# A change to a kernel

A Trainium2 kernel in raw Bass. Each change is traced through the code before it is run; then its result is given, and at the end why.

## The inputs

From the reference program:

~~~python
kernel_name = 'mk_conv_seq_d4_conv_nhwc128_f08b39'
~~~

The reference program's inputs, by name, type and shape:

~~~text
x: float32 [4, 64, 64, 128]
L0_conv_W1: float32 [3, 3, 128, 128]
L0_conv_b1: float32 [128]
L0_conv_W2: float32 [3, 3, 128, 256]
L0_conv_b2: float32 [256]
L0_conv_Wq: float32 [128, 4]
L0_conv_bq: float32 [4]
L0_conv_Wk: float32 [128, 4]
L0_conv_bk: float32 [4]
L0_conv_Wv: float32 [128, 16]
L0_conv_bv: float32 [16]
L0_conv_W3: float32 [128, 128]
L0_conv_b3: float32 [128]
L1_conv_gamma: float32 [1]
L2_conv_W_left: float32 [128, 128]
L2_conv_b_left: float32 [128]
L2_conv_W_right: float32 [128, 128]
L2_conv_b_right: float32 [128]
L2_conv_W_gate: float32 [128, 128]
L2_conv_b_gate: float32 [128]
L2_conv_W_eq: float32 [128, 128]
L2_conv_b_eq: float32 [128]
L2_conv_W_out: float32 [128, 128]
L2_conv_b_out: float32 [128]
L2_conv_ln_scale: float32 [128]
L2_conv_ln_bias: float32 [128]
L3_conv_gamma: float32 [1]
~~~

## The kernel

This version passes the check below. Parts that the changes do not touch are left out, as marked.

~~~python
import numpy as np
import concourse.bass as bass
from concourse import mybir
from contextlib import ExitStack
F32 = mybir.dt.float32
F32R = mybir.dt.float32r
BF16 = mybir.dt.bfloat16
ALU = mybir.AluOpType
ACT = mybir.ActivationFunctionType
AX = mybir.AxisListType
B, H, W, C = 4, 64, 64, 128
N = H * W
P = 128
DQK, DV, HEADS = 4, 16, 8
CHUNK = 512
CHUNKS = N // CHUNK
NG = B * CHUNKS
ROWS = CHUNK // W
TILES = CHUNK // P
TAPS = 9
STEPS = 3 * TAPS
HP, WP = H + 2, W + 2
IMG = HP * WP
NEG = -1e10
EPS_L = 1e-5
R = 2
GROUPS = 8
H2G = 4
NPOS = N // 2
# ... lines 30 to 36 stand in the diff
    return 0 <= g < NG
def lc(g):
    return g % CHUNKS
def pairs(g):
# ... lines 41 to 46 stand in the diff
    return range(n * (u - first) // (STEPS - first), n * (u - first + 1) // (STEPS - first))
def needs_below(g):
    return g + 1 if lc(g) < CHUNKS - 1 else g
MIRRORED = {(1, 0), (0, 2), (1, 2), (0, 3), (1, 3), (3, 2)}
KEPT = {(0, 1): 0, (2, 0): 1, (2, 1): 2, (3, 0): 3, (3, 1): 0, (2, 3): 0}
# ... lines 52 to 72 left out
PAIR = {item: 2 * (n % 2) for n, item in enumerate(ORDER)}
BEFORE = {item: ORDER[n - 2] if n >= 2 else None for n, item in enumerate(ORDER)}
def build_program(nc, x, W1, b1, W2, b2, Wq, bq, Wk, bk, Wv, bv, W3, b3, gamma1,
                  Wleft, bleft, Wright, bright, Wgate, bgate, Weq, beq, Wout, bout, ln_scale, ln_bias, gamma3, out):
    y0 = nc.dram_tensor("after_layer0", (B, H, W, C), F32, kind="Internal").ap()
    ctx = ExitStack()
    with ctx:
# ... lines 80 to 88 left out
        NB = 16
        bias = keep("bias", [P, NB])
        B1, B2A, B2B, QB, KB, BL, BG, BR, BO, G1, G3, BE, MQ, MQB, MK, MKB = range(NB)
        ln_s, ln_b = keep("ln_s", [P, C]), keep("ln_b", [P, C])
        zsum = keep("zsum", [P, 3, KT])
# ... lines 94 to 113 stand in the diff
            mpart = sa("mpart", [P, TILES, CHUNKS])
# ... lines 115 to 149 stand in the diff
        QTh, QTl = [t.rearrange("p (k i) -> p k i", i=2 * P) for t in (TH, TL)]
        Ph = pg[:, 0:2 * IHALF].rearrange("p (a n) -> p a n", a=2)
        Pl = pg[:, 2 * IHALF:4 * IHALF].rearrange("p (a n) -> p a n", a=2)
        Gh = pg[:, 0:2 * CHUNK].rearrange("p (a n) -> p a n", a=2)
        Gl = pg[:, 2 * CHUNK:4 * CHUNK].rearrange("p (a n) -> p a n", a=2)
        stash = res[:, 0:NPOS].rearrange("p (q n) -> p q n", n=CHUNK)
# ... lines 156 to 162 left out
        bA, bB, bC, bS, bT, bP = 0, 1, 2, 3, 5, 7
# ... lines 164 to 168 left out
        out_sent = sem("out_sent")
        xt_loaded = [sem(f"xt_loaded{i}") for i in range(2)]
# ... lines 171 to 178 left out
        S = {n: sem(n) for n in names_a + names_b}
        x_loaded = [sem(f"x_loaded{i}") for i in range(4)]
        xres_loaded = [sem(f"xres_loaded{i}") for i in range(4)]
        y0_stored = [sem(f"y0_stored{i}") for i in range(4)]
# ... lines 183 to 186 left out
        W3S = flat[:, TAPS * 2 * C + 6 * C:TAPS * 2 * C + 14 * C].rearrange("p (h o) -> p h o", o=C)
        weq = obuf[:, 3, 3, :]
        def image(plane, g):
            return plane[:, 1 + lc(g) * ROWS:1 + (lc(g) + 1) * ROWS, 1:1 + W]
        def rows(t):
            return t.rearrange("p (r w) -> p r w", w=W)
# ... lines 193 to 202 stand in the diff
            n = 0
            def load(dst, src):
                nonlocal n
                sp.dma_start(dst, src).then_inc(w_loaded, 16)
                n += 16
            def load_x(g):
                if g >= 4:
                    sp.wait_ge(S["x_transposed"], g - 3)
                sp.dma_start(xin[:, g % 4], pixels(x, g)).then_inc(x_loaded[g % 4], 16)
            def load_residual(g):
                if g >= 4:
                    sp.wait_ge(y0_stored[g % 4], 16 * (g // 4))
                else:
                    sp.wait_ge(dve_set, DVE_SET)
                sp.dma_start(obuf[:, g % 4], pixels(x, g)).then_inc(xres_loaded[g % 4], 16)
# ... lines 218 to 225 stand in the diff
            load(wqk[:, 0], Wq)
            load(wqk[:, 1], Wk)
            load(bqk[:, 0], bcast(bq, P, DQK))
            load(bqk[:, 1], bcast(bk, P, DQK))
            for q in range(4):
                load(W3S[q * G32:q * G32 + DV], W3.rearrange("(h d) o -> d h o", d=DV))
# ... lines 232 to 239 left out
            load(bias[:, B2A:B2A + 1], b2[0:C].rearrange("(c o) -> c o", o=1))
            load(bias[:, B2B:B2B + 1], b2[C:2 * C].rearrange("(c o) -> c o", o=1))
            load(bias[:, G1:G1 + 1], bcast(gamma1, P, 1))
            load(bias[:, G3:G3 + 1], bcast(gamma3, P, 1))
            load(bv_rep[:], bass.AP(tensor=bv.tensor, offset=bv.offset, ap=[[0, P], [0, TILES], [1, DV]]))
            load(b3_rep[:], bcast(b3, P, C))
# ... lines 246 to 254 stand in the diff
                    load_residual(s)
                if chunk_ok(s - 3):
# ... lines 257 to 270 stand in the diff
                    sp.wait_ge(S["x_pool"], 8 * b + 4 + g + 1)
                    sp.wait_ge(S["x_dve"], 8 * b + 4 + g + 1)
                    for r1 in range(R):
# ... lines 274 to 279 stand in the diff
        def _(pe):
            mm, tr = nc.tensor.matmul, nc.tensor.transpose
            def three(o, wh, wl, xh, xl, start, stop):
                mm(o, wh, xh, start=start, stop=False)
                mm(o, wh, xl, start=False, stop=False)
                return mm(o, wl, xh, start=False, stop=stop)
            def spread(o, v):
                for k in range(TILES):
                    last = tr(o[:, k * P:(k + 1) * P], v[:, k:k + 1].to_broadcast([P, P]), ident[:])
                return last
            def transpose_x(g):
                pe.wait_ge(x_loaded[g % 4], 16 * (g // 4 + 1))
                if g > 4:
                    pe.wait_ge(S["c1_ready"], g - 2)
                bank = xt_bank.get(g, bA)
                for t in range(TILES):
                    last = tr(psum[:, bank, t * P:(t + 1) * P], xin[:, g % 4, t, :], ident[:])
                last.then_inc(S["x_transposed"], 1)
            def conv1_tap(g, tap):
                bank = c1_bank.get(g, bA)
# ... lines 300 to 307 left out
                last = three(psum[:, bank, :], w1h[:, tap, :], w1l[:, tap, :],
# ... lines 309 to 311 left out
            def conv2_tap(g, tap, gate):
                bank = bB if gate else bC
# ... lines 314 to 324 left out
                last = three(psum[:, bank, :], w2h[:, tap, o:o + C], w2l[:, tap, o:o + C],
# ... lines 326 to 335 left out
            def project_values(g):
                if g >= 1:
                    pe.wait_ge(S["s_drained"], pairs_before(g))
                for t in range(TILES):
                    last = mm(psum[:, bS, t * G32:(t + 1) * G32], c3[:, t * P:(t + 1) * P], wv32[:], start=True, stop=True)
                last.then_inc(S["v_mm"], 1)
            def transpose_c3(g):
                pe.wait_ge(S["k_ready"], g + 1)
                for t in range(TILES):
                    last = tr(psum[:, bC, t * P:(t + 1) * P], c3[:, t * P:(t + 1) * P], ident[:])
                last.then_inc(S["ct_mm"], 1)
            def max_rows(g):
                pe.wait_ge(S["m_ready"], g + 1)
                pe.wait_ge(S["v_ready"], min(g + 2, NG))
                pe.wait_ge(S["s_drained"], pairs_before(g + 1))
                for t in range(TILES):
                    last = tr(psum[:, bS, t * P:(t + 1) * P], mstat[:, t, :], ident[:])
                last.then_inc(S["m_mm"], 1)
# ... lines 354 to 398 stand in the diff
                    pe.wait_ge(S["att_l"], g)
                e = pairs_before(g) + 2 * n
                pe.wait_ge(S["exp_done"], e + 2)
                key = g - lc(g) + n
                for q in range(4):
                    last = mm(psum[q * G32:(q + 1) * G32, bP, :], vaug[:, (key % VSLOTS) * TILES + q, :], prob[:, (e + q // 2) % 4, q % 2, :],
                              start=n == 0, stop=n == lc(g), tile_position=(0, q * G32))
                last.then_inc(S["pv_done"], 1)
            def attention_out(g):
                s = g + 3
                pe.wait_ge(S["att_l"], g + 1)
                if s < NG:
# ... lines 411 to 417 stand in the diff
                    ts_ = slice(t * P, (t + 1) * P)
                    mm(o, atth[:, ts_], mxh[:], start=True, stop=False)
                    mm(o, attl[:, ts_], mxh[:], start=False, stop=False)
# ... lines 421 to 433 stand in the diff
            for s in range(NG + 3):
                cm, ce, cy = s - 1, s - 2, s - 3
                for u in range(STEPS):
                    if u == 1 and chunk_ok(cy):
                        attend(cy, lc(cy))
                    if u == 2 and chunk_ok(ce):
                        max_rows(ce)
                    if u == 3 and s + 5 < NG:
# ... lines 442 to 466 stand in the diff
                    pe.wait_ge(S["p_ready"], 2 * KT * y + i + 1)
                elif kind == "qt":
                    pe.wait_ge(S["qtl_ready"], 8 * y + 2 * i + 2)
                elif kind == "rd":
                    pe.wait_ge(S["xn_ready"], 8 * (y + 1))
                elif kind == "z" and i == 0:
# ... lines 473 to 481 left out
            def positions(y, kk, bank):
                if y % 2 == 0:
                    pe.wait_ge(xt_loaded[y // 2 % 2], 32 * (y // 4 + 1))
                else:
                    pe.wait_ge(S["ln_ready"], GROUPS * (y // 2) + kk + 1)
                for k in range(2):
                    for r2 in range(R):
                        last = tr(psum[:, bank, (2 * k + r2) * P:(2 * k + r2 + 1) * P],
                                  xtv(y // 2)[:, r2, (2 * kk + k) * P:(2 * kk + k + 1) * P], ident[:])
                last.then_inc(S["qt_mm"], 1)
# ... lines 492 to 530 left out
            def energy(y, ih, j):
# ... lines 532 to 535 left out
                for q in range(2):
                    J, Q = j // TILES, 2 * ih + q
                    if (J, Q) in MIRRORED:
                        src_half, src_last = J // 2, TILES * Q + TILES - 1
                        pe.wait_ge(S["kept_done"], kept_before(y, src_half, src_last + 1))
                        for t in range(TILES):
                            last = tr(psum[:, pair + q, t * P:(t + 1) * P], store[KEPT[Q, J]][t][:, (j % TILES) * P:(j % TILES + 1) * P], ident[:])
                        continue
                    i0 = ih * IHALF + q * CHUNK
                    for r in range(R):
                        last = three(psum[:, pair + q, :], XNH[:, r, j * P:(j + 1) * P], XNL[:, r, j * P:(j + 1) * P],
                                     XNH[:, r, i0:i0 + CHUNK], XNL[:, r, i0:i0 + CHUNK], r == 0, r == 1)
                last.then_inc(S["e_mm"], 1)
            def apply(y, ih, j):
# ... lines 550 to 552 left out
                if j == 0 and ih == 0 and y % 2 == 1:
                    pe.wait_ge(S["z2_ready"], GROUPS * (y // 2 + 1))
                    pe.wait_ge(S["ot_ready"], GROUPS * (y // 2 + 1))
# ... lines 556 to 560 left out
                for r2 in range(R):
                    for q in range(2):
                        i0 = q * CHUNK
# ... lines 564 to 578 stand in the diff
                pair_transposed(y, 3)
                for s in range(GROUPS + 3):
                    if s < GROUPS:
                        p_ = slice(s * CHUNK, (s + 1) * CHUNK)
                        pair = pair_free(("lg", y, s))
                        pe.wait_ge(S["p_sum"], GROUPS * b + s + 1)
# ... lines 585 to 599 left out
                    if 0 <= f < GROUPS:
# ... lines 601 to 604 left out
                        for h in range(H2G):
                            last = tr(psum[:, 5, h * P:(h + 1) * P], oT[:, f % 2, h * P:(h + 1) * P], ident[:])
                        last.then_inc(S["ot_mm"], 1)
                    kk = s - 5
# ... lines 609 to 615 left out
        def _(act):
            a = nc.scalar.activation
            def elu_exp(g):
                act.wait_ge(S["elu_min"], g + 1)
                e = elu_at(g)
                a(e, e, ACT.Exp).then_inc(S["elu_exp"], 1)
            def elu_at(g):
                return {2: th[:, :], 3: ah[:, :], 4: c3[:, :]}.get(g, ebuf[:, g % 2, :]) if g < 5 else ebuf[:, g % 2, :]
            def elu_high(g):
                act.wait_ge(S["elu_read"], g + 1)
                a(image(xeh, g), rows(elu_at(g)), ACT.Copy).then_inc(S["xeh_ready"], 1)
            def c1_high(g):
                act.wait_ge(S["c1_mm"], g + 1)
                a(image(c1h, g), rows(psum[:, c1_bank.get(g, bA), :]), ACT.Identity, bias=bias[:, B1:B1 + 1]).then_inc(S["c1h_ready"], 1)
            def exp_pair(g, i):
                e = pairs_before(g) + i
# ... lines 632 to 645 stand in the diff
            a(sqh[:], sq[:, 0:5, :], ACT.Copy).then_inc(act_set, 1)
            a(mxh[:, 0:C], sq[:, 5, :], ACT.Copy).then_inc(act_set, 1)
            a(mxh[:, C:MC], densel[:], ACT.Copy).then_inc(act_set, 1)
# ... lines 649 to 651 left out
            for s in range(NG + 3):
                ce, cy = s - 2, s - 3
                for u in range(STEPS):
                    if u == 0 and s + 2 < NG:
                        c1_high(s + 2)
                    if u == 3 and chunk_ok(cy):
                        act.wait_ge(S["pv_done"], pairs_before(cy + 1) // 2)
                        if cy >= 1:
                            act.wait_ge(S["mh_mm"], cy)
                        a(atth[:], psum[:, bP, :], ACT.Copy).then_inc(S["att_h"], 1)
                    if u == 5 and s + 5 < NG:
# ... lines 663 to 670 stand in the diff
                            act.wait_ge(S["gate_mm"], s + 1)
                            if s == 0:
                                act.wait_ge(S["xe_ready"], 5)
                            a(th[:], psum[:, bB, :], ACT.Tanh, scale=0.5, bias=bias[:, B2B:B2B + 1]).then_inc(S["th_ready"], 1)
                        if u == 18:
                            act.wait_ge(S["value_mm"], s + 1)
                            a(ah[:], psum[:, bC, :], ACT.Identity, scale=0.5, bias=bias[:, B2A:B2A + 1]).then_inc(S["ah_ready"], 1)
# ... lines 678 to 680 left out
                        if u == 25:
                            act.wait_ge(S["qk_mm"], s + 1)
# ... lines 683 to 691 stand in the diff
                a(QTh[:, 2 * kk:2 * kk + 2, :], src, ACT.Copy).then_inc(S["qth_ready"], 1)
                for k in range(2):
                    n = 16 * y + 2 * kk + k
                    if n >= 4:
                        act.wait_ge(S["sq_ready"], n - 3)
                    a(square[:, n % 4], src[:, k], ACT.Square, accum_out=d2[:, 2 * kk + k:2 * kk + k + 1]).then_inc(S["sq_ready"], 1)
# ... lines 698 to 705 left out
            def spatial_layer(y):
                for ih in range(2):
                    for j in range(KT):
# ... lines 709 to 713 left out
                            act.wait_ge(S["kept_done"], kept_before(*tile_of(n - 1)))
# ... lines 715 to 735 left out
                        elif kind == "pt" and y % 2 == 0:
# ... lines 737 to 739 left out
                        for q in range(2):
                            a(stash[:, q], psum[:, 4 + q, :], ACT.Copy).then_inc(S["stash_act"], 1)
# ... lines 742 to 753 stand in the diff
                pair_high(y, 3)
                act.wait_ge(S["rs_mm"], b + 1)
                for r in range(R):
                    a(rs2[:, :, r], psum[:, 4, 0:H], ACT.Identity, scale=0.5, bias=bias[:, BR:BR + 1]).then_inc(S["rs_ready"], 1)
                for s in range(GROUPS + 3):
                    if s < GROUPS:
                        act.wait_ge(S["gt_mm"], GROUPS * b + s + 1)
# ... lines 761 to 775 left out
                    kk = s - 5
# ... lines 777 to 781 left out
        def _(dve):
            tt, ts, stt = nc.vector.tensor_tensor, nc.vector.tensor_scalar, nc.vector.scalar_tensor_tensor
            red = nc.vector.tensor_reduce
            def elu_at(g):
                return {2: th[:, :], 3: ah[:, :], 4: c3[:, :]}.get(g, ebuf[:, g % 2, :]) if g < 5 else ebuf[:, g % 2, :]
            def elu_min(g):
                dve.wait_ge(S["x_transposed"], g + 1)
                if g >= 5:
                    dve.wait_ge(S["xe_ready"], g - 1)
                ts(elu_at(g), psum[:, xt_bank.get(g, bA), :], 0.0, None, ALU.min).then_inc(S["elu_min"], 1)
            def elu(g):
                dve.wait_ge(S["elu_exp"], g + 1)
                e = elu_at(g)
                stt(e, e, -1.0, psum[:, xt_bank.get(g, bA), :], ALU.add, ALU.max).then_inc(S["elu_read"], 1)
            def c1_low(g):
# ... lines 797 to 808 stand in the diff
            dve.wait_ge(pool_set, POOL_SET)
            for w_, col, k in ((0, QB, 0.25), (1, KB, 1.0)):
                wide = sq[:, w_, :].rearrange("p (g c) -> p g c", c=G32)[:, :, 2:18].rearrange("p g (i d) -> p g i d", d=DQK)
                for i in range(4):
                    ts(wide[:, :, i, :], wqk[:, w_].unsqueeze(1).to_broadcast([P, 4, DQK]), k, None, ALU.mult).then_inc(dve_set, 1)
                sel = rowsel[:, :, 2:18].rearrange("p g (i d) -> p g i d", d=DQK)
                for g in range(4):
                    tt(seltmp[:, 4 * g:4 * g + 4, :], sel[:, g], bqk[:, w_].unsqueeze(1).to_broadcast([P, 4, DQK]), ALU.mult).then_inc(dve_set, 1)
# ... lines 817 to 841 left out
            for s in range(NG + 3):
                cm, ce, cy = s - 1, s - 2, s - 3
                for u in range(STEPS):
# ... lines 845 to 851 left out
                    if u == 4 and chunk_ok(cy):
                        dve.wait_ge(S["att_h"], cy + 1)
                        tt(attl[:], psum[:, bP, :], atth[:].bitcast(F32), ALU.subtract).then_inc(S["att_l"], 1)
                    if u == 5 and chunk_ok(cm):
                        dve.wait_ge(S["ct_mm"], cm + 1)
                        dve.wait_ge(S["xb_ready"], cm + 1)
                        o_ = obuf[:, cm % 4].rearrange("p t c -> p (t c)")
# ... lines 859 to 885 stand in the diff
                            dve.wait_ge(S["ah_ready"], s + 1)
                            if s >= 1:
# ... lines 888 to 891 left out
                            stt(c3[:], th[:], 1.0, ah[:], ALU.add, ALU.mult).then_inc(S["c3_ready"], 1)
                        if u == 26:
                            dve.wait_ge(S["tq_ready"], s + 1)
                            if s >= 3:
# ... lines 896 to 904 stand in the diff
                        dve.wait_ge(S["pv_done"], pairs_before(s - 2) // 2)
# ... lines 906 to 911 stand in the diff
                    dve.wait_ge(S["max_step"], 3 * cm + 1)
                    ts(mneg[:, 1, :], mneg[:, 0, :], -1.0, 1e9, ALU.mult, ALU.min).then_inc(S["max_step"], 1)
                    dve.wait_ge(S["max_step"], 3 * cm + 2)
                    nc.vector.tensor_copy(mnegh[:], mneg[:, 1, :]).then_inc(S["max_step"], 1)
                    dve.wait_ge(S["max_step"], 3 * cm + 3)
# ... lines 917 to 921 left out
            def positions_low(y, kk, bank):
                dve.wait_ge(S["qth_ready"], 8 * y + kk + 1)
                dve.wait_ge(S["sq_ready"], 16 * y + 2 * kk + 2)
                tt(QTl[:, 2 * kk:2 * kk + 2, :], psum[:, bank, :].rearrange("p (k i) -> p k i", k=2),
                   QTh[:, 2 * kk:2 * kk + 2, :].bitcast(F32), ALU.subtract).then_inc(S["qtl_ready"], 1)
# ... lines 927 to 946 left out
            def pair_low(y, i):
                for g in (2 * i, 2 * i + 1):
                    dve.wait_ge(S["pth_ready"], 4 * y + g + 1)
                    gs = slice(g * CHUNK, (g + 1) * CHUNK)
                    src = psum[:, PAIR[("pt", y, i)] + g % 2, :]
                    tt(TL[:, gs], src, TH[:, gs].bitcast(F32), ALU.subtract)
                    red(rpart[:, g, :], src.rearrange("p (h c r) -> p c h r", h=H2G, r=R), AX.XY, ALU.add).then_inc(S["p_sum"], 1)
            def spatial_layer(y, gcol):
# ... lines 955 to 987 left out
                for q in range(2, 4):
                    dve.wait_ge(S["zrow_copied"], 2 * y + q - 1)
                    for r2 in range(R):
                        tt(scaled[:, 2 * r2 + q - 2], psum[:, 4 + 2 * r2 + q - 2, :], zrow[:, q - 2], ALU.mult).then_inc(S["scaled_ready"], 1)
# ... lines 992 to 1004 stand in the diff
                pair_low(y, 3)
                dve.wait_ge(S["p_sum"], GROUPS * (b + 1))
                red(rsum[:], rpart[:, :, :].rearrange("p g c -> p c g"), AX.X, ALU.add).then_inc(S["rs_ready"], 1)
                rs_row = bcast_mid(rs2, H2G)
                dve.wait_ge(S["rs_ready"], 3 * b + 3)
                for s in range(GROUPS + 3):
# ... lines 1011 to 1022 left out
                    kk = s - 5
# ... lines 1024 to 1026 left out
                    if 0 <= f < GROUPS:
# ... lines 1028 to 1032 left out
                        for h in range(H2G):
                            ins = nc.vector.bn_stats(st[:, f % 2, h, :], z[:, h * C:(h + 1) * C])
# ... lines 1035 to 1038 left out
                        for h in range(H2G):
                            ins = nc.vector.bn_aggr(mv[:, f % 2, h, :], st[:, f % 2, h, :])
# ... lines 1041 to 1049 left out
        def _(gp):
# ... lines 1051 to 1112 left out
            def normalised_low(y, q0):
                for q in (q0, q0 + 1):
                    gp.wait_ge(S["xnh_ready"], 8 * y + 2 * q + 1)
                    xs = slice(q * CHUNK, (q + 1) * CHUNK)
                    tt(XNL[:, 0, xs], xn[:, 2 * q % 4], XNH[:, 0, xs].bitcast(F32), ALU.subtract).then_inc(S["xnl_pool"], 1)
            def spatial_layer(y):
                for ih in range(2):
                    for j in range(KT):
                        n = 2 * KT * y + KT * ih + j
                        for q in range(2):
                            if (j // TILES, 2 * ih + q) in KEPT:
                                gp.wait_ge(S["p_ready"], n + 1)
                                nc.gpsimd.tensor_copy(store[KEPT[j // TILES, 2 * ih + q]][j % TILES],
                                                      pexp[:, j % 2, q * CHUNK:(q + 1) * CHUNK]).then_inc(S["kept_done"], 1)
                        if (ih, j) == (0, 3):
                            inverse_norm(y, 1)
                        if (ih, j) == (0, 5):
                            normalised_low(y, 2)
# ... lines 1131 to 1134 left out
                add_rows(y, 3)
            def add_rows(y, q):
                gp.wait_ge(S["scaled_ready"], 8 * y + 2 * q + 1)
# ... lines 1138 to 1145 stand in the diff
                inverse_norm(y, 0)
                normalised_low(y, 0)
                spatial_layer(y)
                for s in range(GROUPS + 4):
                    f = s - 1
                    if 0 <= f < GROUPS:
                        n = GROUPS * b + f
                        gp.wait_ge(S["gh_ready"], n + 1)
# ... lines 1154 to 1180 left out
OUT_SENT = 4 * R * 16
# ... lines 1182 to 1204 left out
~~~

## The check

Each version is built for the chip and then run in the instruction-level simulator with its race detector on. The run must end, and the outputs must be finite and agree with the reference within bounds. A version can fail by a data race, a semaphore race, a deadlock, NaN or inf, wrong values, a read of memory that it has not written, or a refusal by the build. The simulator fills memory that was never written with NaN and refuses most reads of bytes that still belong to an earlier tile.

## Change 1, to the kernel above

~~~diff
--- before.py
+++ after.py
@@ -30,7 +30,7 @@
 KT = NPOS // P
 IHALF = NPOS // 2
 G32 = 32
-KSLOTS = 5
+KSLOTS = 10
 VSLOTS = 10
 MC = C + 2
 def chunk_ok(g):
@@ -41,6 +41,12 @@
     return 2 * (lc(g) + 1)
 def pairs_before(g):
     return sum(pairs(i) for i in range(max(0, g)))
+def units(s):
+    return max([pairs(g) for g in (s - 1, s - 2) if chunk_ok(g)], default=0)
+def max_bank(g, i):
+    return 0 if g == NG - 1 and i % 2 else 3
+def exp_bank(g, i):
+    return 3 if g == NG - 1 and i % 2 else 5
 def share(n, u, first):
     if u < first:
         return range(0)
@@ -94,20 +100,31 @@
         with ExitStack() as one:
             def sa(name, shape, dt=F32):
                 return one.enter_context(nc.sbuf_tensor(name, shape, dt))
+            planes = sa("planes", [P, 4 * IMG + 8], F32R)
+            xeh, xel, c1h, c1l = [planes[:, i * IMG:(i + 1) * IMG].rearrange("p (r c) -> p r c", c=WP) for i in range(4)]
             w1h, w1l = sa("w1h", [P, TAPS, C], F32R), sa("w1l", [P, TAPS, C], F32R)
             w2h, w2l = sa("w2h", [P, TAPS, 2 * C], F32R), sa("w2l", [P, TAPS, 2 * C], F32R)
-            planes = sa("planes", [P, 4 * IMG + 8], F32R)
-            xeh, xel, c1h, c1l = [planes[:, i * IMG:(i + 1) * IMG].rearrange("p (r c) -> p r c", c=WP) for i in range(4)]
-            kop = sa("kop", [P, KSLOTS, CHUNK], F32R)
-            qop = sa("qop", [P, 3, CHUNK], F32R)
-            tq, tk = sa("tq", [P, CHUNK], F32R), sa("tk", [P, CHUNK], F32R)
-            vaug = sa("vaug", [P, VSLOTS * TILES, G32])
-            prob = sa("prob", [P, 4, 2, CHUNK])
             xin = sa("xin", [P, 4, TILES, C])
-            obuf = sa("obuf", [P, 4, TILES, C])
             ebuf = sa("ebuf_a", [P, 2, CHUNK])
             th, ah, c3 = sa("th", [P, CHUNK]), sa("ah", [P, CHUNK]), sa("c3", [P, CHUNK])
             c3h, c3l = sa("c3h", [P, CHUNK], F32R), sa("c3l", [P, CHUNK], F32R)
+            tq, tk = sa("tq", [P, CHUNK], F32R), sa("tk", [P, CHUNK], F32R)
+            identb = sa("identb", [P, P], BF16)
+            mask_q = sa("mask_q", [P, 2 * P], BF16)
+            mask_k = sa("mask_k", [P, CHUNK + 3 * P], BF16)
+            rowsel = sa("rowsel", [P, 4, G32])
+            seltmp = sa("seltmp", [P, 16, DQK])
+            wv32 = sa("wv32", [P, G32])
+            wqk = sa("wqk", [P, 2, DQK])
+            bqk = sa("bqk", [P, 2, DQK])
+            densel = sa("densel", [P, 2])
+            bv_rep = sa("bv_rep", [P, TILES, DV])
+            b3_rep = sa("b3_rep", [P, C])
+            kop = sa("kop", [P, KSLOTS, CHUNK], F32R)
+            qop = sa("qop", [P, 3, CHUNK], F32R)
+            vaug = sa("vaug", [P, VSLOTS * TILES, G32])
+            prob = sa("prob", [P, 4, 2, CHUNK])
+            obuf = sa("obuf", [P, 4, TILES, C])
             atth, attl = sa("atth", [P, CHUNK], F32R), sa("attl", [P, CHUNK], F32R)
             mxh, mxl = sa("mxh", [P, MC], F32R), sa("mxl", [P, MC], F32R)
             mstat = sa("mstat", [P, TILES, P])
@@ -115,35 +132,24 @@
             mneg = sa("mneg", [P, 2, TILES])
             mnegh = sa("mnegh", [P, TILES], F32R)
             rden = sa("rden_a", [P, TILES])
-            wv32 = sa("wv32", [P, G32])
-            identb = sa("identb", [P, P], BF16)
-            mask_q = sa("mask_q", [P, 2 * P], BF16)
-            mask_k = sa("mask_k", [P, CHUNK + 3 * P], BF16)
-            rowsel = sa("rowsel", [P, 4, G32])
-            seltmp = sa("seltmp", [P, 16, DQK])
-            wqk = sa("wqk", [P, 2, DQK])
-            bqk = sa("bqk", [P, 2, DQK])
-            densel = sa("densel", [P, 2])
-            bv_rep = sa("bv_rep", [P, TILES, DV])
-            b3_rep = sa("b3_rep", [P, C])
         with ExitStack() as two:
             def sb(name, shape, dt=F32):
                 return two.enter_context(nc.sbuf_tensor(name, shape, dt))
             XTb = [sb("xt_a", [P, N]), sb("xt_b", [P, N])]
+            t_planes = sb("t_planes", [P, 2 * N], F32R)
             xn_planes = sb("xn_planes", [P, 4 * NPOS], F32R)
-            t_planes = sb("t_planes", [P, 2 * N], F32R)
-            pg = sb("pg", [P, 4 * IHALF], F32R)
-            res = sb("res", [P, N])
-            kept = sb("kept", [P, 16, CHUNK])
             xn = sb("xn", [P, 4, CHUNK])
-            zrow = sb("zrow", [P, 2, CHUNK])
             square = sb("square", [P, 4, 2 * P])
-            rpart = sb("rpart", [P, GROUPS, H])
-            lgbuf = sb("lgbuf", [P, 4, CHUNK])
             d2, rd, gz = sb("d2", [P, KT]), sb("rd", [P, KT]), sb("gz", [P, KT])
             rsum = sb("rsum", [P, H])
             rs2 = sb("rs2", [P, H, 2])
             st, mv, rstd = sb("st", [P, 2, H2G, 6]), sb("mv", [P, 2, H2G, 2]), sb("rstd", [P, 2, H2G])
+            rpart = sb("rpart", [P, GROUPS, H])
+            pg = sb("pg", [P, 4 * IHALF], F32R)
+            res = sb("res", [P, N])
+            kept = sb("kept", [P, 16, CHUNK])
+            zrow = sb("zrow", [P, 2, CHUNK])
+            lgbuf = sb("lgbuf", [P, 4, CHUNK])
         psum = ctx.enter_context(nc.psum_tensor("psum", [P, 8, CHUNK], F32))
         XNH, XNL = [xn_planes[:, i * N:(i + 1) * N].rearrange("p (r n) -> p r n", r=R) for i in range(2)]
         TH, TL = [t_planes[:, i * N:(i + 1) * N] for i in range(2)]
@@ -193,10 +199,10 @@
         def pixels(t, g):
             b, c = divmod(g, CHUNKS)
             return t[b].rearrange("r w c -> (r w) c").rearrange("(k t p) c -> k p t c", t=TILES, p=P)[c]
-        def krows(g):
-            return 64 * (g % 2)
         def kslot(g):
-            return (g // 2) % KSLOTS
+            return g % KSLOTS
+        def first_bank(b):
+            return 3 if b == 0 else 4
         block = ctx.enter_context(nc.Block())
         @block.sync
         def _(sp):
@@ -218,8 +224,10 @@
             def store_chunk(g):
                 sp.wait_ge(S["o_ready"], g + 1)
                 sp.dma_start(pixels(y0, g), obuf[:, g % 4]).then_inc(y0_stored[g % 4], 16)
+            load_x(0)
+            load_x(1)
             sp.dma_start(stage1, W1.rearrange("a b i o -> i (a b) o")).then_inc(w1_loaded, 16)
-            for g in range(4):
+            for g in range(2, 5):
                 load_x(g)
             sp.dma_start(stage2, W2.rearrange("a b i o -> i (a b) o")).then_inc(w2_loaded, 16)
             sp.wait_ge(pool_set, POOL_CLEARED)
@@ -246,9 +254,17 @@
             load(ln_s[:], bcast(ln_scale, P, C))
             load(ln_b[:], bcast(ln_bias, P, C))
             assert n == W_LOADS, n
-            for g in range(4, 8):
+            for g in range(5, 8):
                 load_x(g)
+            def load_batch(b):
+                src = y0[b].rearrange("c (h r) k -> r c h k", r=R)
+                for r1 in range(R):
+                    sp.dma_start(XTb[b % 2][r1:P:R, :].rearrange("p (h k) -> p h k", k=C), src[r1]).then_inc(xt_loaded[b % 2], 16)
             for s in range(NG + 3):
+                if s == NG:
+                    sp.wait_ge(S["value_mm"], NG)
+                    load_batch(0)
+                    load_batch(1)
                 if s + 8 < NG:
                     load_x(s + 8)
                 if s < NG:
@@ -257,14 +273,6 @@
                     store_chunk(s - 3)
             for i in range(4):
                 sp.wait_ge(y0_stored[i], 16 * (NG // 4))
-            def load_batch(b):
-                if b >= 2:
-                    sp.wait_ge(out_sent, OUT_SENT * (b - 1))
-                src = y0[b].rearrange("c (h r) k -> r c h k", r=R)
-                for r1 in range(R):
-                    sp.dma_start(XTb[b % 2][r1:P:R, :].rearrange("p (h k) -> p h k", k=C), src[r1]).then_inc(xt_loaded[b % 2], 16)
-            load_batch(0)
-            load_batch(1)
             for b in range(B):
                 ob = out[b].rearrange("c (g h r) k -> g r c h k", r=R, h=8)
                 for g in range(4):
@@ -274,6 +282,7 @@
                         src = XTb[b % 2][r1:P:R, g * 8 * C:(g + 1) * 8 * C].rearrange("p (h k) -> p h k", k=C)
                         sp.dma_start(ob[g, r1], src).then_inc(out_sent, 16)
                 if b + 2 < B:
+                    sp.wait_ge(out_sent, OUT_SENT * (b + 1))
                     load_batch(b + 2)
             sp.wait_ge(out_sent, OUT_SENT * B)
         @block.tensor
@@ -354,45 +363,54 @@
             def score_pair(g, i):
                 tp, kc = divmod(i, lc(g) + 1)
                 key = g - lc(g) + kc
+                bank = max_bank(g, i)
+                diag = kc == lc(g)
+                width = 2 * (tp + 1) * P if diag else CHUNK
+                for a in range(2):
+                    t = 2 * tp + a
+                    rows_ = slice(a * G32, (a + 1) * G32)
+                    last = mm(psum[:, bank + a, 0:width], qop[rows_, g % 3, t * P:(t + 1) * P], kop[rows_, kslot(key), 0:width],
+                              start=not diag, stop=True, skip_group_check=diag)
+                last.then_inc(S["s_filled"], 1)
+            def score_free(g, i):
                 if i == 0:
                     pe.wait_ge(S["q_ready"], g + 1)
                     pe.wait_ge(S["k_ready"], g + 1)
                     pe.wait_ge(S["v_ready"], g + 1)
                     if g >= 1:
                         pe.wait_ge(S["mq_ready"], g)
+                elif g == NG - 1:
+                    if i >= 2:
+                        pe.wait_ge(S["s_drained"], pairs_before(g) + i - 1)
+                    else:
+                        pe.wait_ge(S["o_ready"], g - 2)
                 else:
                     pe.wait_ge(S["s_drained"], pairs_before(g) + i)
-                diag = kc == lc(g)
-                width = 2 * (tp + 1) * P if diag else CHUNK
-                k0 = krows(key)
-                if diag:
+                tp, kc = divmod(i, lc(g) + 1)
+                if kc == lc(g):
                     for a in range(2):
                         t = 2 * tp + a
-                        mm(psum[:, bS + a, t * P:width], identb[:], mask_q[:, 0:width - t * P], start=True, stop=False, skip_group_check=True)
-                for a in range(2):
-                    t = 2 * tp + a
-                    rows_ = slice(k0 + a * G32, k0 + (a + 1) * G32)
-                    last = mm(psum[:, bS + a, 0:width], qop[rows_, g % 3, t * P:(t + 1) * P], kop[rows_, kslot(key), 0:width],
-                              start=not diag, stop=True, skip_group_check=diag)
-                last.then_inc(S["s_filled"], 1)
-            def exp_pair(g, i):
+                        width = 2 * (tp + 1) * P
+                        mm(psum[:, max_bank(g, i) + a, t * P:width], identb[:], mask_q[:, 0:width - t * P], start=True, stop=False, skip_group_check=True)
+            def exp_free(g, i):
                 e = pairs_before(g) + i
                 if i == 0:
                     pe.wait_ge(S["mq_ready"], g + 1)
-                if e >= 1:
+                if g == NG - 1 and i >= 1:
+                    pe.wait_ge(S["exp_done"], e - 1)
+                elif e >= 1:
                     pe.wait_ge(S["exp_done"], e)
+                if i // 2 == lc(g):
+                    for a in range(2):
+                        o = (TILES - 1 - (2 * (i % 2) + a)) * P
+                        mm(psum[:, exp_bank(g, i) + a, :], identb[:], mask_k[:, o:o + CHUNK], start=True, stop=False)
+            def exp_pair(g, i):
                 kc, t0 = i // 2, 2 * (i % 2)
                 key = g - lc(g) + kc
-                k0 = krows(key)
-                diag = kc == lc(g)
-                if diag:
-                    for a in range(2):
-                        o = (TILES - 1 - (t0 + a)) * P
-                        mm(psum[:, bT + a, :], identb[:], mask_k[:, o:o + CHUNK], start=True, stop=False)
                 for a in range(2):
-                    rows_ = slice(k0 + a * G32, k0 + (a + 1) * G32)
-                    last = mm(psum[:, bT + a, :], kop[rows_, kslot(key), (t0 + a) * P:(t0 + a + 1) * P], qop[rows_, g % 3, :],
-                              start=not diag, stop=True)
+                    rows_ = slice((2 + a) * G32, (3 + a) * G32)
+                    last = mm(psum[:, exp_bank(g, i) + a, :], kop[rows_, kslot(key), (t0 + a) * P:(t0 + a + 1) * P], qop[rows_, g % 3, :],
+                              start=kc != lc(g), stop=True)
                 last.then_inc(S["t_filled"], 1)
             def attend(g, n):
                 if n == 0 and g >= 1:
@@ -411,7 +429,7 @@
                     pe.wait_ge(S["elu_read"], min(s + 6, NG))
                     pe.wait_ge(S["th_ready"], s + 1)
                 else:
-                    pe.wait_ge(S["q_ready"], NG)
+                    pe.wait_ge(S["s_drained"], pairs_before(NG))
                     pe.wait_ge(S["o_ready"], g)
                 for t in range(TILES):
                     o = psum[:, (bA, bB)[t // 2], (t % 2) * MC:(t % 2 + 1) * MC]
@@ -421,13 +439,15 @@
                     last = mm(o, atth[:, ts_], mxl[:], start=False, stop=True)
                 last.then_inc(S["mh_mm"], 1)
             pe.wait_ge(pool_set, POOL_IDENT)
-            for g in range(5):
+            for g in range(4):
                 transpose_x(g)
             pe.wait_ge(act_set, 1)
             pe.wait_ge(dve_set, 1)
             for g in range(3):
                 for tap in range(TAPS):
                     conv1_tap(g, tap)
+                if g == 0:
+                    transpose_x(4)
             pe.wait_ge(pool_set, POOL_SET)
             pe.wait_ge(act_set, ACT_SET)
             pe.wait_ge(dve_set, DVE_SET)
@@ -442,25 +462,31 @@
                         transpose_x(s + 5)
                     if u == 4 and chunk_ok(cm):
                         transpose_c3(cm)
-                    if u == 12 and chunk_ok(cy):
+                    if u == 12 and chunk_ok(cy) and s < NG:
                         attention_out(cy)
                     if s < NG:
                         if u < 2 * TAPS:
                             conv2_tap(s, u % TAPS, u < TAPS)
                         elif s + 3 < NG:
                             conv1_tap(s + 3, u - 2 * TAPS)
-                    if chunk_ok(cm):
-                        for i in share(pairs(cm), u, 3):
+                    for i in share(units(s), u, 4):
+                        score, exps = chunk_ok(cm) and i < pairs(cm), chunk_ok(ce) and i < pairs(ce)
+                        if score:
+                            score_free(cm, i)
+                        if exps:
+                            exp_free(ce, i)
+                        if score:
                             score_pair(cm, i)
-                    if chunk_ok(ce):
-                        for i in share(pairs(ce), u, 5):
-                            if i >= 3 and i % 2 == 1:
-                                attend(ce, (i - 3) // 2)
+                        if exps:
                             exp_pair(ce, i)
+                        if exps and i >= 3 and i % 2 == 1:
+                            attend(ce, (i - 3) // 2)
                     if u == 23 and s < NG:
                         project(s)
                 if s < NG:
                     project_values(s)
+                elif s < NG + 2:
+                    attention_out(cy)
             def pair_free(item):
                 kind, y, i = BEFORE[item] or (None, 0, 0)
                 if kind == "e":
@@ -564,15 +590,17 @@
                         last = three(psum[:, 4 + 2 * r2 + q, :], QTh[:, j, r2 * P:(r2 + 1) * P], QTl[:, j, r2 * P:(r2 + 1) * P],
                                      Ph[:, j % 2, i0:i0 + CHUNK], Pl[:, j % 2, i0:i0 + CHUNK], j == 0, j == KT - 1)
                 last.then_inc(S["ap_mm"], 1)
-            for i in range(4):
-                pe.wait_ge(y0_stored[i], 16 * (NG // 4))
             for b in range(B):
                 y = 2 * b
                 if b >= 1:
                     pe.wait_ge(S["scaled_ready"], 8 * y)
+                else:
+                    pe.wait_ge(S["exp_done"], pairs_before(NG))
                 for kk in range(4):
-                    positions(y, kk, 4 + kk)
-                pe.wait_ge(S["xn_ready"], 8 * y) if b >= 1 else None
+                    positions(y, kk, first_bank(b) + kk)
+                if b == 0:
+                    attention_out(NG - 1)
+                    pe.wait_ge(S["o_ready"], NG)
                 inverse_norms(y, 0, 4)
                 spatial_layer(y)
                 pair_transposed(y, 2)
@@ -632,14 +660,15 @@
                 act.wait_ge(S["t_filled"], e + 1)
                 if e >= 4:
                     act.wait_ge(S["pv_done"], (e - 4) // 2 + 1)
-                a(prob[:, e % 4], psum[:, bT:bT + 2, :], ACT.Exp).then_inc(S["exp_done"], 1)
+                a(prob[:, e % 4], psum[:, exp_bank(g, i):exp_bank(g, i) + 2, :], ACT.Exp).then_inc(S["exp_done"], 1)
             act.wait_ge(w1_loaded, 16)
             a(w1h[:], stage1, ACT.Copy).then_inc(act_set, 1)
             act.wait_ge(S["pads"], PADS)
-            for g in range(5):
-                elu_exp(g)
-            for g in range(5):
-                elu_high(g)
+            for g in range(6):
+                if g < 5:
+                    elu_exp(g)
+                if g >= 1:
+                    elu_high(g - 1)
             act.wait_ge(w2_loaded, 16)
             a(w2h[:], stage2, ACT.Copy).then_inc(act_set, 1)
             act.wait_ge(dve_set, DVE_FOLDED)
@@ -663,8 +692,8 @@
                         elu_exp(s + 5)
                     if u == 8 and s + 5 < NG:
                         elu_high(s + 5)
-                    if chunk_ok(ce):
-                        for i in share(pairs(ce), u, 5):
+                    for i in share(units(s), u, 4):
+                        if chunk_ok(ce) and i < pairs(ce):
                             exp_pair(ce, i)
                     if s < NG:
                         if u == 10:
@@ -683,9 +712,7 @@
                             if s >= 1:
                                 act.wait_ge(S["k_ready"], s)
                             a(tq[:], psum[:, bB, :], ACT.Identity, scale=bias[:, MQ:MQ + 1], bias=bias[:, MQB:MQB + 1]).then_inc(S["tq_ready"], 1)
-                            k0 = krows(s)
-                            a(tk[k0:k0 + 64, :], psum[k0:k0 + 64, bC, :], ACT.Identity, scale=bias[k0:k0 + 64, MK:MK + 1],
-                              bias=bias[k0:k0 + 64, MKB:MKB + 1]).then_inc(S["tk_ready"], 1)
+                            a(tk[:], psum[:, bC, :], ACT.Identity, scale=bias[:, MK:MK + 1], bias=bias[:, MKB:MKB + 1]).then_inc(S["tk_ready"], 1)
             def positions_high(y, kk, bank):
                 act.wait_ge(S["qt_mm"], 8 * y + kk + 1)
                 src = psum[:, bank, :].rearrange("p (k i) -> p k i", k=2)
@@ -742,12 +769,10 @@
                 for q in range(2):
                     act.wait_ge(S["zrow_mm"], 4 * y + q + 3)
                     a(zrow[:, q], psum[:, PAIR[("z", y, 1)] + q, :], ACT.Copy).then_inc(S["zrow_copied"], 1)
-            for i in range(4):
-                act.wait_ge(y0_stored[i], 16 * (NG // 4))
             for b in range(B):
                 y = 2 * b
                 for kk in range(4):
-                    positions_high(y, kk, 4 + kk)
+                    positions_high(y, kk, first_bank(b) + kk)
                 normalised_high(y, 0)
                 spatial_layer(y)
                 pair_high(y, 2)
@@ -797,12 +822,33 @@
                 dve.wait_ge(S["c1h_ready"], g + 1)
                 stt(image(c1l, g), rows(psum[:, c1_bank.get(g, bA), :]), bias[:, B1:B1 + 1], image(c1h, g).bitcast(F32),
                     ALU.add, ALU.subtract).then_inc(S["c1_ready"], 1)
+            def pixels_out(g):
+                dve.wait_ge(S["mh_mm"], g + 1)
+                mh = psum[:, bA:bA + 2, 0:2 * MC].rearrange("p a (t c) -> p a t c", c=MC)
+                rd4 = rden[:, :].rearrange("p (a t) -> p a t", a=2)
+                ts(rd4, mh[:, :, :, C], 1e-10, None, ALU.add).then_inc(S["den_step"], 1)
+                dve.wait_ge(S["den_step"], 2 * g + 1)
+                nc.vector.reciprocal(rden[:], rden[:]).then_inc(S["den_step"], 1)
+                dve.wait_ge(S["den_step"], 2 * g + 2)
+                dve.wait_ge(S["ct_done"], g + 1)
+                for t in range(TILES):
+                    ins = stt(obuf[:, g % 4, t, :], mh[:, t // 2, t % 2, 0:C], rden[:, t:t + 1], obuf[:, g % 4, t, :], ALU.mult, ALU.add)
+                ins.then_inc(S["o_ready"], 1)
+            def max_pair(g, i):
+                tp, kc = divmod(i, lc(g) + 1)
+                width = 2 * (tp + 1) * P if kc == lc(g) else CHUNK
+                dve.wait_ge(S["s_filled"], pairs_before(g) + i + 1)
+                if i == 0 and g >= 1:
+                    dve.wait_ge(S["max_step"], 3 * g)
+                bank = max_bank(g, i)
+                red(mpart[:, 2 * tp:2 * tp + 2, kc], psum[:, bank:bank + 2, 0:width], AX.X, ALU.max).then_inc(S["s_drained"], 1)
             dve.wait_ge(act_set, 1)
             tt(w1l[:], stage1, w1h[:].bitcast(F32), ALU.subtract).then_inc(dve_set, 1)
-            for g in range(5):
-                elu_min(g)
-            for g in range(5):
-                elu(g)
+            for g in range(6):
+                if g < 5:
+                    elu_min(g)
+                if g >= 1:
+                    elu(g - 1)
             dve.wait_ge(act_set, 2)
             tt(w2l[:], stage2, w2h[:].bitcast(F32), ALU.subtract).then_inc(dve_set, 1)
             dve.wait_ge(w_loaded, W_LOADS)
@@ -859,27 +905,11 @@
                         tt(o_, psum[:, bC, :], o_, ALU.add).then_inc(S["ct_done"], 1)
                     if u == 7 and s + 5 < NG:
                         elu(s + 5)
-                    if u == 13 and chunk_ok(cy):
-                        dve.wait_ge(S["mh_mm"], cy + 1)
-                        mh = psum[:, bA:bA + 2, 0:2 * MC].rearrange("p a (t c) -> p a t c", c=MC)
-                        rd4 = rden[:, :].rearrange("p (a t) -> p a t", a=2)
-                        ts(rd4, mh[:, :, :, C], 1e-10, None, ALU.add).then_inc(S["den_step"], 1)
-                        dve.wait_ge(S["den_step"], 2 * cy + 1)
-                        nc.vector.reciprocal(rden[:], rden[:]).then_inc(S["den_step"], 1)
-                        dve.wait_ge(S["den_step"], 2 * cy + 2)
-                        dve.wait_ge(S["ct_done"], cy + 1)
-                        for t in range(TILES):
-                            ins = stt(obuf[:, cy % 4, t, :], mh[:, t // 2, t % 2, 0:C], rden[:, t:t + 1], obuf[:, cy % 4, t, :], ALU.mult, ALU.add)
-                        ins.then_inc(S["o_ready"], 1)
-                    if chunk_ok(cm):
-                        for i in share(pairs(cm), u, 3):
-                            tp, kc = divmod(i, lc(cm) + 1)
-                            width = 2 * (tp + 1) * P if kc == lc(cm) else CHUNK
-                            n = pairs_before(cm) + i
-                            dve.wait_ge(S["s_filled"], n + 1)
-                            if i == 0 and cm >= 1:
-                                dve.wait_ge(S["max_step"], 3 * cm)
-                            red(mpart[:, 2 * tp:2 * tp + 2, kc], psum[:, bS:bS + 2, 0:width], AX.X, ALU.max).then_inc(S["s_drained"], 1)
+                    if u == 13 and chunk_ok(cy) and s < NG:
+                        pixels_out(cy)
+                    for i in share(units(s), u, 4):
+                        if chunk_ok(cm) and i < pairs(cm):
+                            max_pair(cm, i)
                     if s < NG:
                         if u == 19:
                             dve.wait_ge(S["th_ready"], s + 1)
@@ -896,9 +926,7 @@
                                 dve.wait_ge(S["t_filled"], pairs_before(s - 2))
                             stt(qop[:, s % 3, :], psum[:, bB, :], bias[:, QB:QB + 1], tq[:].bitcast(F32), ALU.add, ALU.subtract).then_inc(S["q_ready"], 1)
                             dve.wait_ge(S["tk_ready"], s + 1)
-                            k0 = krows(s)
-                            stt(kop[k0:k0 + 64, kslot(s), :], psum[k0:k0 + 64, bC, :], bias[k0:k0 + 64, KB:KB + 1], tk[k0:k0 + 64, :].bitcast(F32),
-                                ALU.add, ALU.subtract).then_inc(S["k_ready"], 1)
+                            stt(kop[:, kslot(s), :], psum[:, bC, :], bias[:, KB:KB + 1], tk[:].bitcast(F32), ALU.add, ALU.subtract).then_inc(S["k_ready"], 1)
                 if s < NG:
                     dve.wait_ge(S["v_mm"], s + 1)
                     if s >= 3:
@@ -906,6 +934,8 @@
                     src = psum[:, bS, 0:TILES * G32].rearrange("p (t d) -> p t d", d=G32)[:, :, 0:DV]
                     v0 = (s % VSLOTS) * TILES
                     tt(vaug[:, v0:v0 + TILES, 0:DV], src, bv_rep[:], ALU.add).then_inc(S["v_ready"], 1)
+                if chunk_ok(cy) and s >= NG:
+                    pixels_out(cy)
                 if chunk_ok(cm):
                     dve.wait_ge(S["s_drained"], pairs_before(cm + 1))
                     red(mneg[:, 0, :], mpart[:, :, 0:lc(cm) + 1], AX.X, ALU.max).then_inc(S["max_step"], 1)
@@ -992,13 +1022,11 @@
                     dve.wait_ge(S["scaled_ready"], 8 * y + 2 * q + 2)
                     xv = XTv[:, 1, q * CHUNK:(q + 1) * CHUNK]
                     tt(xv, scaled[:, q], xv, ALU.add).then_inc(S["x_dve"], 1)
-            for i in range(4):
-                dve.wait_ge(y0_stored[i], 16 * (NG // 4))
             for b in range(B):
                 y = 2 * b
                 XT = XTb[b % 2]
                 for kk in range(4):
-                    positions_low(y, kk, 4 + kk)
+                    positions_low(y, kk, first_bank(b) + kk)
                 normalise(y, 0, 4)
                 spatial_layer(y, G1)
                 pair_low(y, 2)
@@ -1138,8 +1166,6 @@
                 t = stash[:, q] if q < 2 else scaled[:, q - 2]
                 xv = xtv(y // 2)[:, 0, q * CHUNK:(q + 1) * CHUNK]
                 tt(xv, t, xv, ALU.add).then_inc(S["x_pool"], 1)
-            for i in range(4):
-                gp.wait_ge(y0_stored[i], 16 * (NG // 4))
             for b in range(B):
                 y = 2 * b
                 XT = XTb[b % 2]
~~~

### Trace

1. Hunks in order.
- Constants: KSLOTS 5→10; new `units`, `max_bank`, `exp_bank`.
- SBUF: both allocation lists are reordered.
- `kslot` becomes `g % 10`, `krows` goes, `first_bank` appears.
- SP: x loads reordered; `load_batch(0)` and `(1)` move to s == NG after `value_mm`; the `out_sent` wait moves to the caller.
- PE: score and exp split into free and pair parts; scores use rows 0-63, exps rows 64-127; chunk 31 alternates banks; attention_out moved for s ≥ NG; its late wait changes; transpose_x(4) moves.
- Layer two: the `y0_stored` waits are removed from PE, ACT, DVE and Pool; y=0 positions use banks 3-6.
- ACT and DVE: interleaved prologue, full-height tk and kop, `pixels_out`, `max_pair`.

2. Prologue: does moving transpose_x(4) make a cycle? DVE runs min0, min1, elu0, min2, elu1, min3, elu2, min4, elu3, elu4. PE's conv1(0) needs chunks 0 and 1, and elu(1) precedes min4. PE then transposes chunk 4, min4 proceeds, and elu(3) follows, which conv1(2) needs. `load_x(4)` waits for `x_transposed` 1 and now stands before W2's load, so `x_loaded[0]` reaches 32. The maps `xt_bank` and `c1_bank` are left out; nothing printed makes a cycle.

3. kop: step s overwrites slot s % 10, which held key s-10. That key's last possible reader is chunk s-3 (lc ≤ 7). DVE waits `t_filled >= pairs_before(s - 2)` before the q and k writes, which covers exps through chunk s-3. At s=10, key 0 belongs to batch 0, whose last reader is chunk 7. The slot is free. All 128 rows are written from bank bC, with scale and bias columns that formerly served both halves.

4. Row groups: scores on rows 0 and 32 write banks b and b+1; exps on rows 64 and 96 write 5 and 6 (3 and 4 for odd pairs of chunk 31). Within a pair, distinct row tiles use distinct banks, and the next use of a bank follows a drain wait. In `score_free` for g=31, i=2 waits for `s_drained` base+1, exactly pair 0. In `exp_free`, i=2 waits for `exp_done` base+1, again pair 0. i=1 of the scores takes banks 0 and 1 after `o_ready >= 29`, so pixels_out(28) is done; bank 1's q values were read before the `q_ready` wait at i=0.

5. Chunk 31's exps in banks 3 and 4: max_rows(31) writes bank 3 at s=33. PE waits for `mq_ready >= 32` at i=0, before the odd pair, and `s_drained` for all of chunk 31 was awaited in max_rows. Ordered by those waits.

6. Does the attend move starve ACT? For i=4 ACT needs pv_done of group 0, which PE issues after exp pair 3. For i=2 it needs the last group of the previous chunk, issued at u=1. Both lie ahead in PE order. The last attend is still at u=1 of the next step.

7. Tail: s=32 issues attention_out(29) after all scores are drained; pixels_out(29) needs `mh_mm` 30, then DVE publishes the max of chunk 31. s=33 does 30. At s=34 DVE waits for `mh_mm` 32, while PE first does positions in banks 3-6 after `exp_done` of all pairs and then attention_out(31), which needs `o_ready` 31. No cycle: positions' transposes need only `xt_loaded[0] >= 32`.

8. `load_batch(0)` and `(1)` at s=32 read y0 chunks 0-15. The residual loads of chunks 28-31 waited for `y0_stored[i] >= 112`, hence stores 0-27 have landed. Their destination XTb spans bytes 0-32768 from the phase base. planes starts there; one image plane is 4356*4 = 17424 bytes, so XTb covers xeh and most of xel (to 34848). conv1 finished before `value_mm` 32. This read and this write are ordered.

9. Layout in bytes per partition, without padding, phase one: planes 69728; w1 to 78944; w2 to 97376; xin to 105568; ebuf to 109664; th, ah, c3 to 115808; c3h and c3l to 119904; tq and tk to 124000; constants to 128296; kop +20480 = 148776; qop 154920; vaug 160040; prob 176424; obuf 176424-184616; atth and attl 188712; the rest ends near 191992. Phase two: XTb 32768; t_planes 65536; xn_planes 98304; xn 106496; square 110592; small tensors and rpart to 113888; pg 130272; res 146656; kept 146656-179424; zrow 179424-183520; lgbuf 183520-191712. Without padding, the maximum grows by about 280 bytes; the kept-for-both tensors are partly left out, so the full total cannot be formed.

10. From these: obuf lies under the end of kept, all of zrow and the start of lgbuf. Padding of a few bytes cannot separate them. zrow lies wholly inside obuf, over the slots for chunks 29, 30 and 31.

11. Who orders the last stores' reads of obuf? `store_chunk(g)` is `sp.dma_start(pixels(y0, g), obuf[:, g % 4])` with completion on `y0_stored`. Store 28 is issued at s=31, and 29, 30, 31 at s=32, 33, 34. Formerly each compute engine waited for 16*8 = 128 on all four. All four such waits are deleted. SP keeps its own after its loop.

12. Could another semaphore carry it? `o_ready >= NG` on PE says DVE wrote obuf, before the DMA even reads it. `xt_loaded[0]` and `[1]` come from DMAs issued at s=32 before stores 29-31; the Trainium skill's page on DMA says completion is not FIFO per issuing engine, and ordering comes from the full completion semaphore. The first load issued after SP's `y0_stored` waits is `load_batch(2)`, needed only at b=2. The whole of b=0 therefore has no printed path from those stores to compute.

13. Writers in b=0: Pool's `tensor_copy(store[KEPT...])` fills the stores at y=0 (the definition of `store` is left out), ACT writes `a(zrow[:, q], ...)` at y=0, and lgbuf follows in the gating stage. ACT's zrow write overlaps obuf slots 1-3 while stores 29-31 have no completion edge to it. That is a write after an unordered DMA read. Inner spatial lines are left out, but the old version's up-front waits made any later `y0_stored` wait needless, and the diff adds none.

14. Other early phase-two writes: QTh and QTl at 32768-65536 lie on xel's end and the c1 planes, finished with conv2; square and d2 lie over ebuf and th, last read before q_ready. Neither touches obuf, atth or rden, so the overlap of positions with attention_out(31) closes.

15. Weighing: queues, banks and counts hold up where printed. The deleted completion waits leave the final y0 stores reading obuf while layer two reuses those bytes; in time the stores may well be done, but nothing orders them. The forecast is a data race in SBUF, reported at the first kept or zrow write over obuf, with hidden lines the only doubt.

Verdict before the run: it fails with a data race (chance of passing: 24 in 100).

### Result

The version failed with a data race.

~~~text
RaceCondition: Single-core race (core 0)
WRITE(kept) without proper synchronization with prior op READ(obuf) that updates y0_stored1 to 128, but this WRITE only waited on y0_stored1 >= 112. The prior op is SDMA packets on HWDGE queue of SP (qSPDynamicHW) engines 0,1,2,3,4,5,6,7,8,9,10,11,12,13,14,15 (#127 on engine 0).
Prior Instruction I-271 :  SP DMACopy wait:S[o_ready]>=30 out=[dt.float32@after_layer0_set+1900544:[[128, 128], [16384, 4], [1, 128]]] in=[dt.float32@obuf_set+512:[[2048, 128], [128, 4], [1, 128]]] queue=qSPDynamicHW mode=Copy oob_is_err=True cce_op=AluOpType.bypass single_packet=False ant_dge_precooked=True  update:S[y0_stored1]+=16
Current Instruction I-24569 :  PL TensorCopy wait:S[p_ready]>=16 out=[dt.float32@kept_set+7680:[[8192, 128], [1, 512]]] in=[dt.float32@res_set+3072:[[4096, 128], [1, 512]]]  update:S[kept_done]++1
~~~

## Trying a fix

Steps 11 and 13 found this: I-271 is store 29, reading obuf slot 1, and I-24569 is Pool's copy into `store`, elements 7680-8191 of kept, about 1 KiB of which overlaps that slot. Waiting for 128 on PE before the energies reaches kept, zrow and lgbuf writers.

~~~diff
--- before.py
+++ after.py
@@ -602,4 +602,6 @@
                     attention_out(NG - 1)
                     pe.wait_ge(S["o_ready"], NG)
+                    for i in range(4):
+                        pe.wait_ge(y0_stored[i], 16 * (NG // 4))
                 inverse_norms(y, 0, 4)
                 spatial_layer(y)
~~~

PE issues the energies only after all stores land, and `p_ready` likely carries that order to Pool, as `zrow_mm` does to ACT. No cycle is added: store 31 needs `o_ready` 32, which needs `mh_mm` 32, issued just above by attention_out(31). The early positions keep their overlap. The doubt is a left-out early writer over obuf, or a second race from the reordered tensors that the first one hid. Chance of passing: 82 in 100.

The patched version passed the check.

The run confirms that a count of 128 awaited on PE reaches the kept writes, and shows no second fault in the simulator; the patched version was not run on a chip. The patch cures the fault. It gives up the overlap of the last stores with the inverse norms and the first energies. Waits on Pool and ACT before their layer-two loops would be another place, untested. That `lgbuf` is reached rests on left-out lines.

## Why change 1 failed

The rule comes from the message and from the Trainium skill's DMA page: a lower count on a DMA's semaphore does not prove the transfer done, and the full count does. Before the change, PE, ACT, DVE and Pool each waited for the full count on all four `y0_stored` semaphores ahead of layer two.

On a chip nothing orders the pair, so corruption is possible in principle. The store is issued long before tile 15, so actual harm is unlikely; not run.

The trace in hindsight. Steps 9 to 13 decided it: byte ranges, the deleted waits, and no other path from stores 29-31. Recounted without padding, the layout sums hold, including `kept` ending at 179424 and `obuf` starting at 176424. One detail of step 15 is off: it expected the report at the first kept or `zrow` write over `obuf`. By the same sums `kept[14]` (175328-177376) already overlaps `obuf[:, 0]`, the slot of chunk 28, one tile earlier, yet the message names the next tile. A likely reason is that store 28, unlike 29 to 31, is issued before `load_batch(0)`: within one ring a later packet's write comes after an earlier packet's read, so `xt_loaded` can carry that store's reads.

Step 13 rested on the unprinted definition of `store`, which offset 7680 = 15*512 bears out. The doubt about an unseen `y0_stored` wait is settled too. Step 2 left the bank maps open. The patched version supports the closures of steps 2 to 8 in the simulator only.

To carry over. When completion waits between two phases are removed or SBUF is laid out anew, compute the byte ranges of the last buffers that DMAs still read and of the next phase's tensors. For each overlap, find a wait for the full count of the last DMA, not of the round before, or another wait that is ordered after its reads, such as one for the full count of a later DMA that writes on every ring the last DMA used.
